# Rework of the chunked recurrence at the end of the kernel: first guess, chunk hand-over between passes, and staged batch-norm application

A Trainium2 kernel in raw Bass, reviewed for correctness before it was run.

## The reference

~~~python
import numpy as np
import jax
import jax.numpy as jnp
def _softmax(x, axis=-1):
    return jax.nn.softmax(x, axis=axis)
def _gelu(x):
    return jax.nn.gelu(x, approximate=True)
def _silu(x):
    return jax.nn.silu(x)
def _sigmoid(x):
    return jax.nn.sigmoid(x)
def _layernorm(x, axis=-1, eps=1e-05):
    m = jnp.mean(x, axis=axis, keepdims=True)
    v = jnp.var(x, axis=axis, keepdims=True)
    return (x - m) / jnp.sqrt(v + eps)
def _scatter_add(tgt, idx, src, axis=0):
    return tgt.at[idx].add(src)
def _segment_sum(src, seg, n):
    return jax.ops.segment_sum(src, seg, n)
kernel_name = 'mk_conv_attn_hybrid_d2_conv_nchw128_r2_a4537f'
def setup_inputs(seed: int=0):
    np.random.seed(seed)
    _w = jnp.asarray
    def _rec_inputs():
        import jax
        import jax.numpy as jnp
        _gk = jax.random.key(seed)
        x = -0.0005207 + 1.001 * jax.random.normal(jax.random.fold_in(_gk, 1), (4, 64, 32, 32), jnp.float32)
        return x
    x = _rec_inputs()
    def _L0_conv_setup():
        import jax, jax.numpy as jnp
        import numpy as np
        B, C, H, W = (4, 64, 32, 32)
        HEADS = 4
        HD = C // HEADS
        HIDDEN = 2 * C
        EPS = 1e-05
        def layernorm(x, w, b):
            mu = jnp.mean(x, axis=-1, keepdims=True)
            var = jnp.mean(jnp.square(x - mu), axis=-1, keepdims=True)
            return (x - mu) * jax.lax.rsqrt(var + EPS) * w + b
        key = jax.random.key(seed)
        ks = jax.random.split(key, 8)
        s = 0.02
        return {'x': jax.random.normal(ks[0], (B, C, H, W), dtype=jnp.float32), 'ln1_w': jnp.ones((C,), jnp.float32), 'ln1_b': jnp.zeros((C,), jnp.float32), 'qkv_w': jax.random.normal(ks[1], (3 * C, C), jnp.float32) * s, 'proj_w': jax.random.normal(ks[2], (C, C), jnp.float32) * s, 'proj_b': jnp.zeros((C,), jnp.float32), 'ln2_w': jnp.ones((C,), jnp.float32), 'ln2_b': jnp.zeros((C,), jnp.float32), 'fc1_w': jax.random.normal(ks[3], (HIDDEN, C), jnp.float32) * s, 'fc1_b': jnp.zeros((HIDDEN,), jnp.float32), 'fc2_w': jax.random.normal(ks[4], (C, HIDDEN), jnp.float32) * s, 'fc2_b': jnp.zeros((C,), jnp.float32)}
    _L0_conv_all = _L0_conv_setup()
    _L0_conv_in = {k: v for k, v in _L0_conv_all.items() if k in ('ln1_w', 'ln1_b', 'qkv_w', 'proj_w', 'proj_b', 'ln2_w', 'ln2_b', 'fc1_w', 'fc1_b', 'fc2_w', 'fc2_b')}
    del _L0_conv_all
    def _L1_attn_setup():
        import jax, jax.numpy as jnp
        import numpy as np
        EMB, HEADS, K = (64, 8, 32)
        key = jax.random.key(seed)
        ks = jax.random.split(key, 6)
        b, t, e, h = (2, 1024, EMB, HEADS)
        s = 1.0 / np.sqrt(e).astype(np.float32)
        x = jax.random.normal(ks[0], (b, t, e), jnp.float32)
        Wq = jax.random.normal(ks[1], (e * h, e), jnp.float32) * s
        Wk = jax.random.normal(ks[2], (e * h, e), jnp.float32) * s
        Wv = jax.random.normal(ks[3], (e * h, e), jnp.float32) * s
        Wu = jax.random.normal(ks[4], (e, h * e), jnp.float32) * (1.0 / np.sqrt(h * e).astype(np.float32))
        bu = jnp.zeros((e,), jnp.float32)
        return {'x': x, 'Wq': Wq, 'Wk': Wk, 'Wv': Wv, 'Wu': Wu, 'bu': bu}
    _L1_attn_all = _L1_attn_setup()
    _L1_attn_in = {k: v for k, v in _L1_attn_all.items() if k in ('Wq', 'Wk', 'Wv', 'Wu', 'bu')}
    del _L1_attn_all
    def _L1_ffn_setup():
        import jax, jax.numpy as jnp
        import numpy as np
        BN_EPS = 1e-05
        key = jax.random.key(seed)
        k1, k2, k3 = jax.random.split(key, 3)
        B, T, I, H = (32, 1024, 64, 64)
        x = jax.random.normal(k1, (B, T, I), dtype=jnp.float32)
        W = jax.random.normal(k2, (H, I), dtype=jnp.float32) * (1.0 / np.sqrt(I))
        V = jnp.linalg.qr(jax.random.normal(k3, (H, H), dtype=jnp.float32))[0]
        gamma = jnp.ones((H,), dtype=jnp.float32)
        beta = jnp.zeros((H,), dtype=jnp.float32)
        return {'x': x, 'W': W, 'V': V, 'gamma': gamma, 'beta': beta}
    _L1_ffn_all = _L1_ffn_setup()
    _L1_ffn_in = {k: v for k, v in _L1_ffn_all.items() if k in ('W', 'V', 'gamma', 'beta')}
    del _L1_ffn_all
    return {'x': x, 'L0_conv_ln1_w': _L0_conv_in['ln1_w'], 'L0_conv_ln1_b': _L0_conv_in['ln1_b'], 'L0_conv_qkv_w': _L0_conv_in['qkv_w'], 'L0_conv_proj_w': _L0_conv_in['proj_w'], 'L0_conv_proj_b': _L0_conv_in['proj_b'], 'L0_conv_ln2_w': _L0_conv_in['ln2_w'], 'L0_conv_ln2_b': _L0_conv_in['ln2_b'], 'L0_conv_fc1_w': _L0_conv_in['fc1_w'], 'L0_conv_fc1_b': _L0_conv_in['fc1_b'], 'L0_conv_fc2_w': _L0_conv_in['fc2_w'], 'L0_conv_fc2_b': _L0_conv_in['fc2_b'], 'L1_attn_Wq': _L1_attn_in['Wq'], 'L1_attn_Wk': _L1_attn_in['Wk'], 'L1_attn_Wv': _L1_attn_in['Wv'], 'L1_attn_Wu': _L1_attn_in['Wu'], 'L1_attn_bu': _L1_attn_in['bu'], 'L1_ffn_W': _L1_ffn_in['W'], 'L1_ffn_V': _L1_ffn_in['V'], 'L1_ffn_gamma': _L1_ffn_in['gamma'], 'L1_ffn_beta': _L1_ffn_in['beta']}
def reference(x, L0_conv_ln1_w, L0_conv_ln1_b, L0_conv_qkv_w, L0_conv_proj_w, L0_conv_proj_b, L0_conv_ln2_w, L0_conv_ln2_b, L0_conv_fc1_w, L0_conv_fc1_b, L0_conv_fc2_w, L0_conv_fc2_b, L1_attn_Wq, L1_attn_Wk, L1_attn_Wv, L1_attn_Wu, L1_attn_bu, L1_ffn_W, L1_ffn_V, L1_ffn_gamma, L1_ffn_beta):
    import jax
    import jax.numpy as jnp
    def _L0_conv_ref(x, ln1_w, ln1_b, qkv_w, proj_w, proj_b, ln2_w, ln2_b, fc1_w, fc1_b, fc2_w, fc2_b):
        import jax, jax.numpy as jnp
        import numpy as np
        B, C, H, W = (4, 64, 32, 32)
        HEADS = 4
        HD = C // HEADS
        HIDDEN = 2 * C
        EPS = 1e-05
        def layernorm(x, w, b):
            mu = jnp.mean(x, axis=-1, keepdims=True)
            var = jnp.mean(jnp.square(x - mu), axis=-1, keepdims=True)
            return (x - mu) * jax.lax.rsqrt(var + EPS) * w + b
        b, c, h, w = x.shape
        n = h * w
        x_ln = layernorm(jnp.transpose(x, (0, 2, 3, 1)), ln1_w, ln1_b)
        qkv = jnp.einsum('bhwc,oc->bohw', x_ln, qkv_w)
        q, k, v = jnp.split(qkv, 3, axis=1)
        q = q.reshape(b, HEADS, HD, n)
        k = k.reshape(b, HEADS, HD, n)
        v = v.reshape(b, HEADS, HD, n)
        scale = 1.0 / jnp.sqrt(jnp.float32(HD))
        scores = jnp.einsum('bhdn,bhdm->bhnm', q, k) * scale
        attn = jax.nn.softmax(scores, axis=-1)
        out = jnp.einsum('bhnm,bhdm->bhdn', attn, v)
        out = out.reshape(b, c, h, w)
        out = jnp.einsum('bchw,oc->bohw', out, proj_w) + proj_b[None, :, None, None]
        x = x + out
        x_ln2 = layernorm(jnp.transpose(x, (0, 2, 3, 1)), ln2_w, ln2_b)
        x_flat = x_ln2.reshape(b, n, c)
        hdn = jax.nn.gelu(jnp.einsum('bnc,oc->bno', x_flat, fc1_w) + fc1_b, approximate=False)
        x_mlp = jnp.einsum('bno,co->bnc', hdn, fc2_w) + fc2_b
        x_mlp = jnp.transpose(x_mlp.reshape(b, h, w, c), (0, 3, 1, 2))
        return x + x_mlp
    def _L1_attn_ref(x, Wq, Wk, Wv, Wu, bu):
        import jax, jax.numpy as jnp
        import numpy as np
        EMB, HEADS, K = (64, 8, 32)
        b, t, e = x.shape
        h, k = (HEADS, K)
        tp = t + k - 1
        scale = e ** 0.25
        xp = jnp.pad(x, ((0, 0), (k - 1, 0), (0, 0)))
        q = (x @ Wq.T).reshape(b, t, h, e) / scale
        kk = (xp @ Wk.T).reshape(b, tp, h, e) / scale
        v = (xp @ Wv.T).reshape(b, tp, h, e)
        idx = jnp.arange(t)[:, None] + jnp.arange(k)[None, :]
        kw = kk[:, idx]
        vw = v[:, idx]
        dot = jnp.einsum('bthe,btkhe->bthk', q, kw)
        attn = jax.nn.softmax(dot, axis=-1)
        out = jnp.einsum('bthk,btkhe->bthe', attn, vw)
        out = out.reshape(b, t, h * e)
        return out @ Wu.T + bu
    def _L1_ffn_ref(x, W, V, gamma, beta):
        import jax, jax.numpy as jnp
        import numpy as np
        BN_EPS = 1e-05
        B, T, H = (x.shape[0], x.shape[1], W.shape[0])
        Wx = jnp.einsum('bti,hi->bth', x, W)
        flat = Wx.reshape(B * T, H)
        mean = jnp.mean(flat, axis=0)
        var = jnp.var(flat, axis=0)
        Wx = ((flat - mean) * jax.lax.rsqrt(var + BN_EPS) * gamma + beta).reshape(B, T, H)
        Vt = V.T
        def step(yt, wx_t):
            yt = jax.nn.sigmoid(wx_t + yt @ Vt)
            return (yt, yt)
        y0 = jnp.zeros((B, H), dtype=Wx.dtype)
        _, ys = jax.lax.scan(step, y0, jnp.swapaxes(Wx, 0, 1))
        return jnp.swapaxes(ys, 0, 1)
    def _gn(v, G=32, eps=1e-05):
        B_, C_, H_, W_ = v.shape
        g = v.reshape(B_, G, C_ // G, H_, W_)
        m = jnp.mean(g, axis=(2, 3, 4), keepdims=True)
        s = jnp.var(g, axis=(2, 3, 4), keepdims=True)
        return ((g - m) / jnp.sqrt(s + eps)).reshape(v.shape)
    def _ln_c(v, eps=1e-06):
        m = jnp.mean(v, axis=1, keepdims=True)
        s = jnp.var(v, axis=1, keepdims=True)
        return (v - m) / jnp.sqrt(s + eps)
    def _ln_t(v, eps=1e-05):
        m = jnp.mean(v, axis=-1, keepdims=True)
        s = jnp.var(v, axis=-1, keepdims=True)
        return (v - m) / jnp.sqrt(s + eps)
    def _to_tokens(v):
        B_, C_, H_, W_ = v.shape
        return v.reshape(B_, C_, H_ * W_).transpose(0, 2, 1)
    def _from_tokens(t, like):
        B_, C_, H_, W_ = like.shape
        return t.transpose(0, 2, 1).reshape(B_, C_, H_, W_)
    x = _L0_conv_ref(x, L0_conv_ln1_w, L0_conv_ln1_b, L0_conv_qkv_w, L0_conv_proj_w, L0_conv_proj_b, L0_conv_ln2_w, L0_conv_ln2_b, L0_conv_fc1_w, L0_conv_fc1_b, L0_conv_fc2_w, L0_conv_fc2_b)
    t = _to_tokens(x)
    t = t + _L1_attn_ref(_ln_t(t), L1_attn_Wq, L1_attn_Wk, L1_attn_Wv, L1_attn_Wu, L1_attn_bu)
    t = t + _L1_ffn_ref(_ln_t(t), L1_ffn_W, L1_ffn_V, L1_ffn_gamma, L1_ffn_beta)
    x = _from_tokens(t, x)
    return x
_drawn_inputs = setup_inputs
def setup_inputs(seed=0):
    import zlib
    import numpy as np
    out = dict(_drawn_inputs(seed))
    spreads = {'L0_conv_ln1_w': (1.0, 0.6),
     'L0_conv_ln1_b': (0.0, 0.8),
     'L0_conv_proj_b': (0.0, 0.1),
     'L0_conv_ln2_w': (1.0, 0.6),
     'L0_conv_ln2_b': (0.0, 2.0),
     'L0_conv_fc1_b': (0.0, 0.57),
     'L0_conv_fc2_b': (0.0, 0.1),
     'L1_attn_bu': (0.0, 0.1),
     'L1_ffn_gamma': (1.0, 0.6),
     'L1_ffn_beta': (0.0, 0.507)}
    factors = {'L0_conv_qkv_w': 8.0, 'L0_conv_proj_w': 8.0, 'L0_conv_fc1_w': 3.204}
    for name, (base, spread) in spreads.items():
        noise = np.random.default_rng([zlib.crc32(name.encode()), seed]).standard_normal(out[name].shape)
        drawn = base * np.exp(spread * noise) if base else spread * noise
        out[name] = jnp.asarray(drawn.astype(out[name].dtype))
    for name, factor in factors.items():
        out[name] = (out[name] * factor).astype(out[name].dtype)
    return out
~~~

## The kernel before

This version passed the check below.

Parts that the change does not touch are left out, as marked.

~~~python
from contextlib import ExitStack
import concourse.bass as bass
from concourse import mybir
F32 = mybir.dt.float32
BF16 = mybir.dt.bfloat16
I32 = mybir.dt.int32
ALU = mybir.AluOpType
ACT = mybir.ActivationFunctionType
AX_X = mybir.AxisListType.X
P = 128
B, C, N = 4, 64, 1024
HALF = N // 2
H0 = 4
HD = C // H0
HP = P // H0
KT = N // P
PARTS = 3
RUNS = (((0, 0), (1, 1)), ((0, 1), (0, 2)), ((1, 0), (2, 0)))
TERMS = sum(len(r) for r in RUNS)
KQ = TERMS * HD
PART_OF_ROW = tuple(sum((tuple(term[q] for term in r) for r in RUNS), ()) for q in range(2))
QT = KT // 2
ROWS = H0 * QT
PIECES = ROWS * 2
UNITS = KT * 2
H1 = 8
W = 32
TQ = 4
TG = HALF // TQ
NG = P // (H1 * TQ)
GU = TG // NG
GK = W + TQ
BLOCKS = HALF // W
BK = 2 * W
BQ = H1 * W
PAD = W - 1
XW = HALF + W
WX_PARTS = B + 1
STAGES = 4
TOKS = 2
PAIRS = BLOCKS // 2
PPS = PAIRS // STAGES
PPT = PAIRS // TOKS
UPS = GU // STAGES
UPB = UPS // 2
RC = HALF // STAGES
GSEL = 2
UPG = GU // GSEL
UQ = NG * TQ
M1_ROWS = GSEL * PARTS * UPG
MASKED = -1e30
L = 8
CH = HALF // L
RUNNERS = 2
BR = B // RUNNERS
COLS = BR * CH
FIRSTS = (6, 0, 0)
WARM = sum(L - first for first in FIRSTS[:-1])
ALL_PASSES = 2 * CH
START_TOL = 2.0 ** -18
GRAM_LIMIT = 4.0
VECTORS = ["ln1_w", "ln1_b", "proj_b", "ln2_w", "ln2_b", "fc1_b", "fc2_b", "attn_b", "gamma", "beta"]
FIRST = {"mean_c": P, "center": P, "vectors": len(VECTORS), "eye": C, "wq": P, "wk": P, "wv": P}
REST = {"ident": P, "mean_all": P, "shift_half": P, "den_select": P, "window_mask": UPB * 2 * GK + P,
        "block_ones": C, "unit_tokens": P, "part_scale": 4, "wproj": C, "wproj_c": P, "wfc1": 2 * P, "wfc2": C, "w_in": P, "v_rec": P}
EARLY = {"w1q": H1 * C, "w1k": H1 * C, "w1v": H1 * C, "w1u": H1 * C, "unit_select": UPG * P}
def layernorm_stages(b, which, i=0):
    return [(n, b, which, i) for n in ("ln_mean", "ln_square", "ln_var", "ln_scale")]
def project_stages(b):
    return [*layernorm_stages(b, 1), ("project", b), ("split", b), ("project_v", b)]
def max_end(b, half):
    return [("max_neg", b, half), ("max_rows", b, half), ("max_parts", b, half)]
def mlp_stages(b):
    return [("den", b), ("den_exp", b), ("o_norm", b, 0), ("o_norm", b, 1), ("proj", b), *layernorm_stages(b, 2), ("fc1", b), ("fc2", b)]
UNIFY_CUT = 3
VALUES_AFTER = 4
MAX_EARLY = 4
def unify_parts(b):
    return 2 if b == B - 1 else 1
def out_stages(b, i):
    return [*layernorm_stages(b, 4, i), ("wx", b, i)]
def window_stages(b):
    out = [("keys", b), ("round", b)]
# ... lines 84 to 106 left out
MAX_AT = (
# ... lines 108 to 129 left out
LAYER_AT = (
# ... lines 131 to 141 left out
END_AT = (
    214, 216, 217, 217, 220, 221, 221, 222, 224, 227, 227, 229, 229, 231, 231,
)
UNIFY_AT = (
    275, 275, 275, 275, 277, 278, 278, 278, 278,
)
RELAY_AT = 3
# ... lines 149 to 157 left out
def order_of_stages():
# ... lines 159 to 175 left out
    for i, stage in enumerate([*main, None]):
        for passed in range(4):
            while done[1] < late and among[done[1]][1] <= 4 * i + passed:
                out.append(among[done[1]][0])
                done[1] += 1
            while done[0] < len(maxima) and maxima[done[0]][1] <= i:
                out.append(maxima[done[0]][0])
                done[0] += 1
                if passed < 3:
                    break
        if stage:
            out.append(stage)
    end = [*mlp_stages(B - 1), *layernorm_stages(B - 1, 3)]
    unify = [*(("unify", B - 1, h, 0) for h in range(0, H1, 2)), *out_stages(B - 1, 0)]
    return out + between(layer[late:], [(x, n - late) for x, n in zip(end, END_AT)], [(x, n - late) for x, n in zip(unify, UNIFY_AT)])
def build(nc, a, out):
    with ExitStack() as ctx:
        def sb(name, shape, dt=F32):
            return ctx.enter_context(nc.sbuf_tensor(name, shape, dt))
        def sem(name):
            return ctx.enter_context(nc.semaphore(name))
        pack = {n: sb("s_" + n, [P, sum(cols.values())]) for n, cols in (("first", FIRST), ("rest", REST))}
        zs = sb("zs", [P, TG * H1 * TQ])
        pack["early"] = zs[:, 0:sum(EARLY.values())]
        t = {}
        for which, cols in (("first", FIRST), ("rest", REST), ("early", EARLY)):
            at = 0
            for n, width in cols.items():
                t[n] = pack[which][:, at:at + width]
                at += width
        v = {n: t["vectors"][:, i:i + 1] for i, n in enumerate(VECTORS)}
        for n in ("w1q", "w1k", "w1v", "w1u"):
            t[n] = t[n].rearrange("p (h m) -> p h m", h=H1)
        t["wfc1"] = t["wfc1"].rearrange("p (a m) -> p a m", a=2)
        t["unit_select"] = t["unit_select"][0:M1_ROWS + UQ, :].rearrange("p (u m) -> p u m", u=UPG)
        eps = sb("eps", [P, 1])
        unit_sel = sb("unit_sel", [M1_ROWS + UQ, UPG, P], BF16)
        win_mask = sb("win_mask", [TQ, UPB * 2 * GK + P], BF16)
        abd = sb("abd", [P, H1, P])
        gbd = sb("gbd", [P, H1, P])
        zeros16 = abd[:, :, :].rearrange("p h m -> p (h m)").bitcast(BF16)
        ones16 = unit_sel[:, :, :].rearrange("p u m -> p (u m)")
        X = sb("X", [P, B, HALF])
        ln_d = sb("ln_d", [P, HALF])
        ln_q = sb("ln_q", [P, HALF])
        ln_l = sb("ln_l", [P, HALF])
        ln_r = sb("ln_r", [P, HALF])
        x_ln = sb("x_ln", [P, HALF])
        qk_bias = sb("qk_bias", [P, 2])
        v_bias = sb("v_bias", [P, 1])
        fc1_bias = sb("fc1_bias", [P, 1])
# ... lines 227 to 232 left out
        QX = [x[0:KQ + PARTS, :, :, :] for x in QX_all]
        KX = [x[0:KQ + PARTS, :, :, :] for x in KX_all]
        VT = [sb(f"VT{i}", [P, KT, H0, HP]) for i in range(2)]
# ... lines 236 to 271 left out
        x3 = sb("x3", [P, B, HALF])
        wx = sb("wx", [P, L, B, CH])
        ys = probs[:, 0, :, :].rearrange("p a n -> p (a n)").rearrange("p (s b c) -> p s b c", s=L, b=B)
        y0 = sb("y0", [P, B, CH])
        y0n, ydiff = (x[:, 0:B * CH].rearrange("p (b c) -> p b c", b=B) for x in (ln_q, ln_l))
        stat = sb("stat", [P, 16])
        bn_parts = sb("bn_parts", [P, WX_PARTS, 6])
        flag = sb("flag", [1, 2], I32)
        res = probs[:, 1, :, :]
        T = ctx.enter_context(nc.psum_tensor("T", [P, 3, 512], F32))
        O = ctx.enter_context(nc.psum_tensor("O", [P, 512], F32))
        R = ctx.enter_context(nc.psum_tensor("R", [P, 4, 512], F32))
        scratch = nc.dram_tensor("qk_scratch", [B, 2, 2, PARTS, HD, H0, HALF], BF16, kind="Internal").ap()
        names = """x0_in first_in x_in rest_in early_in fills pool_fills unit_sel_done abd_mm gbd_mm abd_done
            ln_ctr ln_sq ln_var ln_log ln_rstd ln_norm
            bias_mm bias_done fold_mm fold_done qk_mm v_mm qk_hi qk_rst qk_mid qk_lo qk_dram qk_in v_copied
            max_mm max_red negmax negmax_t mx_h mx_r mx_m mx_done shift_in
            st_mm exp_done pv_mm o_copied den_mm den_log rden_done den_prod rden_new o_normed proj_mm x1_done
            fc1_mm gelu_done fc2_mm x2_done
            xp_pad xbd_cast z_mm z_copied z_cast tok_mm tok_copied
            sel_zero sel_done lay_mm lay_in lay_in2
            sw_mm sw_max m1_rep m1_t m1_h m1_r m1_m m1_done
            s1_mm p1_exp den1_mm den1_log rden1_done pv1_mm y1_done fin_mm x3_even x3_done
            wx_mm wx_copied bn_part bn_own bn_mm bn_mean bn_shift bn_sq bn_var bn_log bn_rstd bn_a bn_b bn_done
            gram_mm gram_sum gram_share ydiff_m pre_mm y_done ends_mm y0_moved y0_done ydiff_a ydiff_b
            dmax_t flag_a flag_b xpre_mm xy_done xends_mm xy0_done res_done xres_done out_done""".split()
        g = {n: sem(n) for n in names}
        def half_rows(h):
            return slice(h * C, (h + 1) * C)
        def qk_rows(q, half):
            return half_rows(q ^ half)
        def bias_bank(half):
            return (R[:, 3, :], O[:, :])[half]
        timeline = order_of_stages()
        lns = [a for name, *a in timeline if name == "ln_mean"]
        def ln_no(b, which, i=0):
            return lns.index([b, which, i])
        def ln_cols(b, which, i):
            r0, r1 = unify_rounds(b, i) if which == 4 else (0, STAGES)
            return slice(r0 * RC, r1 * RC)
        def ln_in(b, which, i):
            return {1: X[:, b, :], 2: x1[:, :], 3: x2s[b % 2][:, :], 4: x3[:, b, :]}[which][:, ln_cols(b, which, i)]
        def apart(b, which=2):
            return b == B - 1 and which in (2, 3)
        def ln_bufs(b, which, i=0):
            return {n: x[:, ln_cols(b, which, i)] for n, x in (last_ln if apart(b, which) else own_ln).items()}
        def ln_bank(b, which, i, k):
            if apart(b, which):
                bank = T[:, k, :]
            elif which == 4 and i + 1 < unify_parts(b):
                bank = R[:, 3 - k, :]
            elif which == 4 and b == B - 1:
                bank = T[:, k, :]
            else:
                bank = R[:, k, :]
            return bank[:, ln_cols(b, which, i)]
        def chunks(b, i):
            c = ln_cols(b, 4, i)
# ... lines 330 to 342 left out
        LAID = 4 * H0 - 1
        QK_READS = sum(len(r) // len({term[q] for term in r}) for r in RUNS for q in range(2))
# ... lines 345 to 361 left out
        OWN, LENT = (0, 1, 2), (3, 6)
# ... lines 363 to 397 left out
        def rden1(b, r):
            return last_rden if b == B - 1 and r % 2 else rden[:, :, :]
        def rnn_bank(step, i):
            bank = (T[:, 0, :], T[:, 1, :], T[:, 2, :], R[:, 3, :])[2 * i + step % 2]
            return bank[:, 0:COLS].rearrange("p (b c) -> p b c", b=BR)
# ... lines 403 to 409 left out
        def _(sp):
# ... lines 411 to 414 left out
            load_x(0, 1, "x0_in")
            sp.dma_start(pack["first"][:], a["first"]).then_inc(g["first_in"], 16)
            sp.dma_start(pack["early"], a["early"]).then_inc(g["early_in"], 16)
            sp.dma_start(pack["rest"][:], a["rest"]).then_inc(g["rest_in"], 16)
            load_x(1, B, "x_in")
            def relayout(b):
# ... lines 421 to 431 left out
                for run_ in RUNS:
                    for q, dst in enumerate((QX[b % 2], KX[b % 2])):
                        parts = sorted({term[q] for term in run_})
                        p0, n = parts[0], len(parts)
                        for again in range(len(run_) // n):
                            at = row + again * HD
                            sp.dma_start(dst[at:at + n * HD, :, :, :].rearrange("p a h n -> p a (h n)"),
                                         scratch[b, :, q, p0:p0 + n].rearrange("a r d h n -> (r d) a (h n)")
                                         ).then_inc(g["qk_in"], 16)
                    row += len(run_) * HD
            def shift_rows(b, half):
                sp.wait_ge(g["mx_done"], 2 * b + half + 1)
# ... lines 444 to 447 left out
            def store():
                for half in range(2):
                    sp.dma_start(out[:, :, half * HALF:(half + 1) * HALF].rearrange("b c n -> c b n"),
                                 res[half_rows(half), :, :]).then_inc(g["out_done"], 16)
            sp.wait_ge(g["res_done"], 1)
            store()
            sp.wait_ge(g["out_done"], 32)
            sp.wait_ge(g["flag_b"], 1)
            moved = sp.value_load(flag[0:1, 0:1])
            with sp.If(moved):
                sp.wait_ge(g["xres_done"], 1)
                store()
                sp.wait_ge(g["out_done"], 64)
        @block.gpsimd
        def _(pool):
            nc.gpsimd.memset(eps[:], 1e-5).then_inc(g["pool_fills"], 1)
            nc.gpsimd.memset(sel, 0.0).then_inc(g["sel_zero"], 1)
            for i in range(2):
                nc.gpsimd.memset(VT[i][:], 0.0).then_inc(g["pool_fills"], 1)
            pool.wait_ge(g["pool_fills"], 3)
            for i in range(2):
                nc.gpsimd.memset(VT[i][:, :, :, HD:HD + 1], 1.0).then_inc(g["pool_fills"], 1)
            nc.gpsimd.memset(xp[:], 0.0)
            nc.gpsimd.memset(xbd16[:], 0.0)
            nc.gpsimd.memset(y0[:], 0.5).then_inc(g["pool_fills"], 1)
            for i in range(2):
                pool.wait_ge(g["pool_fills"], 6 + i)
                nc.gpsimd.memset(KX[i][KQ:KQ + PARTS, :, :, :], 1.0).then_inc(g["pool_fills"], 1)
        @block.tensor
        def _(pe):
            mm = nc.tensor.matmul
            def keep_clock(n, src=zeros16, bank=T[:, 2, :]):
                for _ in range(n):
                    mm(bank, src[:, 0:P], src[:, 0:512], start=True, stop=True)
            def ln_mean(b, which, i):
                if which == 1 and b >= 3:
                    pe.wait_ge(g["wx_copied"], b - 2)
                elif which == 1 and b:
                    pe.wait_ge(g["qk_rst"], 2 * b)
                    pe.wait_ge(g["x_in"], 32)
                    if b == 1:
                        pe.wait_ge(g["lay_in"], LAID)
                        pe.wait_ge(g["fold_done"], 3)
                    elif b == 2:
# ... lines 492 to 500 left out
            def ln_var(b, which, i):
                if which == 1 and b < 1:
                    keep_clock(5)
                if b == B - 1 and which in (3, 4) and i + 1 == (unify_parts(b) if which == 4 else 1):
                    keep_clock(5, ones16)
                pe.wait_ge(g["ln_sq"], ln_no(b, which, i) + 1)
# ... lines 507 to 644 left out
            def windows(b, r):
# ... lines 646 to 648 left out
                if b < B - 1:
                    pe.wait_ge(*((g["sw_max"], b * STAGES + r) if r else (g["tok_copied"], (b + 1) * TOKS)))
                elif r == 1:
                    pe.wait_ge(g["tok_copied"], (b + 1) * TOKS)
# ... lines 653 to 738 left out
            def products():
                pe.wait_ge(g["early_in"], 16)
                pe.wait_ge(g["rest_in"], 16)
                pe.wait_ge(g["pool_fills"], 8)
                pe.wait_ge(g["lay_in"], LAID)
                mm(R[:, 1, 0:1], t["wv"], v["ln1_b"], start=True, stop=True)
                mm(R[:, 1, 1:2], t["wfc1"][0:C, 0, :], v["ln2_b"][0:C, :], start=True, stop=True).then_inc(g["fold_mm"], 1)
                for h in range(H1):
                    for half in range(2):
                        last = mm(R[half_rows(half), 2, h * C:(h + 1) * C],
                                  t["w1q"][:, h, :], t["w1k"][:, h, :], start=True, stop=True)
                last.then_inc(g["abd_mm"], 1)
                for h in range(H1):
                    for half in range(2):
                        last = mm(O[half_rows(half), h * C:(h + 1) * C],
                                  t["w1v"][:, h, :], t["w1u"][:, h, :], start=True, stop=True)
                last.then_inc(g["gbd_mm"], 1)
                pe.wait_ge(g["fold_done"], 2)
                mm(R[:, 1, 2:3], t["wproj_c"], v_bias[:], start=True, stop=True).then_inc(g["fold_mm"], 1)
            pe.wait_ge(g["fills"], 1)
            keep_clock(7)
            pe.wait_ge(g["x0_in"], 32)
            pe.wait_ge(g["first_in"], 16)
            run({"products": products, "ln_mean": ln_mean, "ln_var": ln_var, "project": project, "project_v": project_v,
                 "relay": relay, "max_piece": max_piece, "max_rows": max_rows, "scores": scores, "values": values, "den": den, "proj": proj, "fc1": fc1, "fc2": fc2, "keys": keys,
                 "queries": queries, "tokens": tokens, "windows": windows, "win_rows": win_rows, "blk_scores": blk_scores,
                 "blk_den": blk_den, "blk_pv": blk_pv, "unify": unify, "wx": wx_})
            keep_clock(3, ones16, O[:, :])
            pe.wait_ge(g["wx_copied"], WX_PARTS)
            keep_clock(4, ones16, O[:, :])
            pe.wait_ge(g["bn_own"], 1)
            mm(R[:, 0, 0:2], t["mean_all"], stat[:, 0:2], start=True, stop=True).then_inc(g["bn_mm"], 1)
            mm(R[:, 2, 0:P], t["v_rec"], t["v_rec"], start=True, stop=True).then_inc(g["gram_mm"], 1)
            keep_clock(10, ones16, O[:, :])
            pe.wait_ge(g["bn_done"], 1)
            def rnn_step(step, first, i, done, at):
                n = at + (step - first) * RUNNERS + i
                bank = rnn_bank(step, i)
                prev = ys[:, step - 1] if step > first else y0
                mm(bank, t["ident"], wx[:, step, i * BR:(i + 1) * BR, :], start=True, stop=False)
                if step > first:
                    pe.wait_ge(done, n - RUNNERS + 1)
                return mm(bank, t["v_rec"], prev[:, i * BR:(i + 1) * BR, :], start=False, stop=True)
            at = 0
            for ps, first in enumerate(FIRSTS):
                if ps:
                    pe.wait_ge(g["y0_done"], ps)
                if ps == 1:
                    pe.wait_ge(g["bn_done"], 2)
                for step in range(first, L):
                    for i in range(RUNNERS):
                        rnn_step(step, first, i, g["y_done"], at).then_inc(g["pre_mm"], 1)
                at += (L - first) * RUNNERS
                pe.wait_ge(g["y_done"], at)
                mm(R[:, 0, 0:B], t["shift_half"], ys[:, L - 1, :, CH - 1], start=True, stop=True).then_inc(g["ends_mm"], 1)
            pe.wait_ge(g["ydiff_b"], 1)
            mm(R[0:1, 1, 0:P], stat[:, 12:13], t["ident"], start=True, stop=True).then_inc(g["dmax_t"], 1)
            pe.wait_ge(g["flag_b"], 1)
            moved = pe.value_load(flag[0:1, 0:1])
            with pe.If(moved):
                with pe.Fori(0, ALL_PASSES) as i:
                    for step in range(L):
                        for runner in range(RUNNERS):
                            rnn_step(step, 0, runner, g["xy_done"], i * (L * RUNNERS)).then_inc(g["xpre_mm"], 1)
                    pe.wait_ge(g["xy_done"], i * (L * RUNNERS) + L * RUNNERS)
                    mm(R[:, 0, 0:B], t["shift_half"], ys[:, L - 1, :, CH - 1], start=True, stop=True).then_inc(g["xends_mm"], 1)
                    pe.wait_ge(g["xy0_done"], i + 1)
        @block.scalar
        def _(act):
            A = nc.scalar.activation
            def ln_square(b, which, i):
                act.wait_ge(g["ln_ctr"], ln_no(b, which, i) + 1)
                A(ln_bufs(b, which, i)["ln_q"], ln_bank(b, which, i, 0), ACT.Square).then_inc(g["ln_sq"], 1)
            def ln_var(b, which, i):
                buf = ln_bufs(b, which, i)
                act.wait_ge(g["ln_var"], ln_no(b, which, i) + 1)
                A(buf["ln_l"], ln_bank(b, which, i, 1), ACT.Ln, bias=eps[:, 0:1]).then_inc(g["ln_log"], 1)
                act.wait_ge(g["ln_log"], ln_no(b, which, i) + 1)
                A(buf["ln_r"], buf["ln_l"], ACT.Exp, scale=-0.5).then_inc(g["ln_rstd"], 1)
            def project(b):
                if b == 1:
                    act.wait_ge(g["lay_mm"], 4 * H0)
                elif b:
                    act.wait_ge(g["qk_dram"], 64 * (b - 1))
                else:
                    act.wait_ge(g["bias_done"], 2)
                for half in range(2):
                    act.wait_ge(g["qk_mm"], 2 * b + half + 1)
                    A(hi_rows[:, half, :], R[:, half, :], ACT.Identity, bias=qk_bias[:, half:half + 1]).then_inc(g["qk_hi"], 1)
            def project_v(b):
                act.wait_ge(g["v_mm"], b + 1)
# ... lines 830 to 840 left out
            def scores(b, u, h):
# ... lines 842 to 844 left out
                act.wait_ge(g["st_mm"], H0 * n + h + 1)
                A(probs[:, u % 2, h, :], ring["scores", b, u, h], ACT.Exp, scale=HD ** -0.5).then_inc(g["exp_done"], 1)
            def den(b):
                act.wait_ge(g["den_mm"], b + 1)
                A(recip_bufs(b)[0], pair(b), ACT.Ln).then_inc(g["den_log"], 1)
            def den_exp(b):
                act.wait_ge(g["den_log"], b + 1)
                A(recip_bufs(b)[1], recip_bufs(b)[0], ACT.Exp, scale=-1.0).then_inc(g["rden_done"], 1)
            def fc1(b):
                act.wait_ge(g["fc1_mm"], b + 1)
                A(hid[:, :, :], pair(b), ACT.Gelu, bias=fc1_bias[:, 0:1]).then_inc(g["gelu_done"], 1)
                nc.scalar.preload_act_table_set("natural_log_exp_and_others")
            def queries(b, h):
# ... lines 858 to 865 left out
            def blk_den(b, r):
# ... lines 867 to 872 left out
                if r >= 2 or (r and b + 1 < B):
                    act.wait_ge(g["y1_done"], n - (b == B - 1))
                A(rden1(b, r), rlog[:, :, :], ACT.Exp, scale=-1.0).then_inc(g["rden1_done"], 1)
            def wx_(b, i):
                act.wait_ge(g["wx_mm"], b + 1 + i)
                A(wx[:, :, b, chunks(b, i)], wx_bank(b, i).rearrange("p (c s) -> p s c", s=L), ACT.Copy).then_inc(g["wx_copied"], 1)
            def products():
                act.wait_ge(g["fold_mm"], 1)
                A(v_bias[:], R[:, 1, 0:1], ACT.Copy).then_inc(g["fold_done"], 1)
                A(fc1_bias[:], R[:, 1, 1:2], ACT.Identity, bias=v["fc1_b"]).then_inc(g["fold_done"], 1)
                act.wait_ge(g["abd_mm"], 1)
                act.wait_ge(g["fills"], 2)
                for half in range(2):
                    A(abd[half_rows(half), :, half_rows(half)],
                      R[half_rows(half), 2, :].rearrange("p (h m) -> p h m", h=H1),
                      ACT.Copy, scale=0.125).then_inc(g["abd_done"], 1)
                act.wait_ge(g["gbd_mm"], 1)
                for half in range(2):
                    A(gbd[half_rows(half), :, half_rows(half)],
                      O[half_rows(half), :].rearrange("p (h m) -> p h m", h=H1),
                      ACT.Copy).then_inc(g["abd_done"], 1)
                act.wait_ge(g["fold_mm"], 2)
                A(proj_bias[:], R[:, 1, 2:3], ACT.Identity, bias=v["proj_b"]).then_inc(g["fold_done"], 1)
            act.wait_ge(g["pool_fills"], 5)
            nc.scalar.preload_act_table_set("natural_log_exp_and_others")
            act.wait_ge(g["sel_zero"], 1)
            act.wait_ge(g["first_in"], 16)
            for q in range(2):
                for i, r in enumerate(PART_OF_ROW[q]):
                    last = A(sel[:, q, r, i, :], t["eye"], ACT.Copy)
            last.then_inc(g["sel_done"], 1)
            run({"products": products, "relay": relay, "ln_square": ln_square, "ln_var": ln_var, "project": project, "project_v": project_v, "scores": scores, "den": den,
                 "den_exp": den_exp, "fc1": fc1, "queries": queries, "blk_scores": blk_scores, "blk_den": blk_den, "wx": wx_})
            act.wait_ge(g["bn_var"], 1)
            A(stat[:, 7:8], stat[:, 6:7], ACT.Ln, bias=eps[:, 0:1]).then_inc(g["bn_log"], 1)
            act.wait_ge(g["bn_log"], 1)
            A(stat[:, 8:9], stat[:, 7:8], ACT.Exp, scale=-0.5).then_inc(g["bn_rstd"], 1)
            nc.scalar.preload_act_table(ACT.Sigmoid)
            def states(step, i):
                return A(ys[:, step, i * BR:(i + 1) * BR, :], rnn_bank(step, i), ACT.Sigmoid)
            order = [(step, i) for first in FIRSTS for step in range(first, L) for i in range(RUNNERS)]
            for n, (step, i) in enumerate(order):
                act.wait_ge(g["pre_mm"], n + 1)
                states(step, i).then_inc(g["y_done"], 1)
            act.wait_ge(g["flag_b"], 1)
            moved = act.value_load(flag[0:1, 0:1])
            with act.If(moved):
                with act.Fori(0, ALL_PASSES) as i:
                    for step in range(L):
                        for runner in range(RUNNERS):
                            act.wait_ge(g["xpre_mm"], i * (L * RUNNERS) + step * RUNNERS + runner + 1)
                            states(step, runner).then_inc(g["xy_done"], 1)
        @block.vector
        def _(dve):
            TT, TS, STT = nc.vector.tensor_tensor, nc.vector.tensor_scalar, nc.vector.scalar_tensor_tensor
            def masks():
                dve.wait_ge(g["early_in"], 16)
                dve.wait_ge(g["rest_in"], 16)
                nc.vector.tensor_copy(win_mask[:], t["window_mask"][0:TQ, :])
                for gs in range(GSEL):
                    nc.vector.tensor_copy(m1_part[M1_ROWS:M1_ROWS + UQ, gs, :], t["unit_tokens"][M1_ROWS:M1_ROWS + UQ, :])
                nc.vector.tensor_copy(unit_sel[:], t["unit_select"]).then_inc(g["unit_sel_done"], 1)
            def ln_scale(b, which, i):
                buf = ln_bufs(b, which, i)
                dve.wait_ge(g["ln_rstd"], ln_no(b, which, i) + 1)
                if which == 3 and b:
                    dve.wait_ge(g["s1_mm"], STAGES * b)
                dst, centered = ln_dst(b, which, i), ln_bank(b, which, i, 0)
                if which < 3:
                    last = STT(dst, centered, v[f"ln{which}_w"], buf["ln_r"], ALU.mult, ALU.mult)
                else:
                    last = TT(dst, centered, buf["ln_r"], ALU.mult)
                last.then_inc(g["ln_norm"], 1)
            def project(b):
                if b:
                    dve.wait_ge(g["qk_lo"], b)
                else:
                    for half in range(2):
                        dve.wait_ge(g["bias_mm"], half + 1)
# ... lines 952 to 1001 left out
            def o_norm_(b, half):
# ... lines 1003 to 1005 left out
                _, first, step = (x[:, half, :] for x in recip_bufs(b))
                TT(step, pair(b)[:, half, :], first, ALU.mult).then_inc(g["den_prod"], 1)
                dve.wait_ge(g["den_prod"], n)
                STT(step, step, 2.0, first, ALU.subtract, ALU.mult, reverse0=True).then_inc(g["rden_new"], 1)
                dve.wait_ge(g["rden_new"], n)
                TT(o_norm[:, half, :], o_sb[:, half, :], step, ALU.mult).then_inc(g["o_normed"], 1)
# ... lines 1012 to 1048 left out
            def win_rows(b):
                dve.wait_ge(g["m1_t"], b + 1)
                ps = R[rows1, 0, 0:GSEL * P].rearrange("p (g n) -> p g n", g=GSEL)
                nc.vector.tensor_copy(m1_hi[:], ps).then_inc(g["m1_h"], 1)
                dve.wait_ge(g["m1_h"], b + 1)
                STT(m1_rest[:], m1_hi[:], t["part_scale"][rows1, 0:1], ps, ALU.mult, ALU.add).then_inc(g["m1_r"], 1)
            def win_parts(b):
                dve.wait_ge(g["m1_r"], b + 1)
# ... lines 1057 to 1068 left out
            def wx_part(b, i):
                dve.wait_ge(g["wx_copied"], b + 1 + i)
                nc.vector.bn_stats(bn_parts[:, b + i, :], wx[:, :, b, chunks(b, i)]).then_inc(g["bn_part"], 1)
            def unify(b, h0, i):
                if h0 + 2 < H1:
# ... lines 1074 to 1077 left out
                for half in range(2):
                    rows = half_rows(half)
                    STT(x3[rows, b, cols], unify_bank(b, i, half)[rows, cols], v["attn_b"][rows, :], x2s[b % 2][rows, cols],
                        ALU.add, ALU.add).then_inc(g["x3_even"], 1)
                for half in range(2):
                    rows = half_rows(half)
                    dve.wait_ge(g["x3_even"], 2 * (b + i) + half + 1)
                    last = TT(x3[rows, b, cols], x3[rows, b, cols], unify_bank(b, i, half)[half_rows(1 - half), cols], ALU.add)
                last.then_inc(g["x3_done"], 1)
            nc.vector.memset(abd[:], 0.0).then_inc(g["fills"], 1)
# ... lines 1088 to 1090 left out
            run({"masks": masks, "relay": relay, "ln_scale": ln_scale, "project": project, "split": split,
                 "o_norm": o_norm_, "round": round_keys, "wx": wx_part, "max_piece": max_piece, "max_neg": max_neg,
                 "max_rows": max_rows, "max_parts": max_parts, "values": values, "proj": proj, "fc2": fc2, "keys": keys,
                 "round_query": round_query, "tokens": tokens, "win_max": win_max, "win_rows": win_rows, "win_parts": win_parts,
                 "blk_out": blk_out, "unify": unify})
            dve.wait_ge(g["bn_part"], WX_PARTS)
            nc.vector.bn_aggr(stat[:, 0:2], bn_parts[:]).then_inc(g["bn_own"], 1)
            dve.wait_ge(g["bn_mm"], 1)
            TT(stat[:, 3:4], R[:, 0, 0:1], stat[:, 0:1], ALU.subtract).then_inc(g["bn_shift"], 1)
            TS(stat[:, 5:6], R[:, 0, 0:1], -1.0, None, ALU.mult).then_inc(g["bn_mean"], 1)
            dve.wait_ge(g["bn_shift"], 1)
            TT(stat[:, 4:5], stat[:, 3:4], stat[:, 3:4], ALU.mult).then_inc(g["bn_sq"], 1)
            dve.wait_ge(g["bn_sq"], 1)
            TT(stat[:, 6:7], R[:, 0, 1:2], stat[:, 4:5], ALU.add).then_inc(g["bn_var"], 1)
            dve.wait_ge(g["bn_rstd"], 1)
            TT(stat[:, 9:10], stat[:, 8:9], v["gamma"], ALU.mult).then_inc(g["bn_a"], 1)
            dve.wait_ge(g["bn_a"], 1)
            STT(stat[:, 10:11], stat[:, 5:6], stat[:, 9:10], v["beta"], ALU.mult, ALU.add).then_inc(g["bn_b"], 1)
            dve.wait_ge(g["bn_b"], 1)
            for steps in (wx[:, FIRSTS[0]:, :, :], wx[:, 0:FIRSTS[0], :, :]):
                flat = steps.rearrange("p s b c -> p (s b c)")
                TS(flat, flat, stat[:, 9:10], stat[:, 10:11], ALU.mult, ALU.add).then_inc(g["bn_done"], 1)
            def result(step):
                return TT(res[:].rearrange("p b (c s) -> p b c s", s=L)[:, :, :, step], ys[:, step],
                          x3[:].rearrange("p b (c s) -> p b c s", s=L)[:, :, :, step], ALU.add)
            def new_starts(dst, last_sem):
                nc.vector.tensor_copy(dst[:, :, 1:CH], ys[:, L - 1, :, 0:CH - 1])
                nc.vector.tensor_copy(dst[:, :, 0], R[:, 0, 0:B]).then_inc(last_sem, 1)
            dve.wait_ge(g["gram_mm"], 1)
            nc.vector.tensor_reduce(stat[:, 11:12], R[:, 2, 0:P], AX_X, ALU.add, apply_absolute_value=True).then_inc(g["gram_sum"], 1)
            dve.wait_ge(g["gram_sum"], 1)
            TS(stat[:, 14:15], stat[:, 11:12], 1.0 / GRAM_LIMIT, None, ALU.mult).then_inc(g["gram_share"], 1)
            for ps in range(1, len(FIRSTS)):
                dve.wait_ge(g["ends_mm"], ps)
                new_starts(y0, g["y0_done"])
            for step in range(L):
                dve.wait_ge(g["y_done"], (WARM + step + 1) * RUNNERS)
                last = result(step)
            last.then_inc(g["res_done"], 1)
            dve.wait_ge(g["ends_mm"], len(FIRSTS))
            new_starts(y0n, g["y0_moved"])
            dve.wait_ge(g["y0_moved"], 1)
            TT(ydiff[:], y0n[:], y0[:], ALU.subtract).then_inc(g["ydiff_a"], 1)
            dve.wait_ge(g["ydiff_a"], 1)
            nc.vector.tensor_reduce(stat[:, 15:16], ydiff[:].rearrange("p b c -> p (b c)"), AX_X, ALU.max,
                                    apply_absolute_value=True).then_inc(g["ydiff_m"], 1)
            dve.wait_ge(g["ydiff_m"], 1)
            STT(stat[:, 12:13], stat[:, 15:16], 1.0 / START_TOL, stat[:, 14:15], ALU.mult, ALU.max).then_inc(g["ydiff_b"], 1)
            dve.wait_ge(g["dmax_t"], 1)
            nc.vector.tensor_reduce(stat[0:1, 13:14], R[0:1, 1, 0:P], AX_X, ALU.max).then_inc(g["flag_a"], 1)
            dve.wait_ge(g["flag_a"], 1)
            TS(flag[0:1, 0:1], stat[0:1, 13:14], 1.0, None, ALU.is_gt)
            nc.vector.tensor_copy(y0[:], y0n[:]).then_inc(g["flag_b"], 1)
            dve.wait_ge(g["flag_b"], 1)
            moved = dve.value_load(flag[0:1, 0:1])
            with dve.If(moved):
                with dve.Fori(0, ALL_PASSES) as i:
                    dve.wait_ge(g["xends_mm"], i + 1)
                    new_starts(y0, g["xy0_done"])
                dve.wait_ge(g["out_done"], 32)
                for step in range(L):
                    last = result(step)
                last.then_inc(g["xres_done"], 1)
def kernel(**inputs):
# ... lines 1155 to 1168 left out
    arr["eye"] = np.tile(np.eye(C, dtype=f), (2, 1))
# ... lines 1170 to 1176 left out
    for q in range(TQ):
        arr["window_mask"][q, :UPB * 2 * GK] = np.tile(np.where((k >= q) & (k - q < W), 0.0, MASKED), UPB * 2)
# ... lines 1179 to 1226 left out
    for n in arrays:
        aps[n] = nc.dram_tensor(n, arrays[n].shape, mybir.dt.from_np(arrays[n].dtype), kind="ExternalInput").ap()
    out = nc.dram_tensor("result", (B, C, N), F32, kind="ExternalOutput").ap()
# ... lines 1230 to 1233 left out
~~~

## The change

The recurrence over 1024 tokens runs as 128 chunks of eight steps whose start states are refined from pass to pass. The change replaces the two-step warm-up from 0.5 with a direct guess, the sigmoid of the normalised input at each chunk's last step, computed by the scalar engine with batch-norm scale and bias folded in. A pass now starts straight from the previous pass's end states: one matmul takes the shifted chunks and a small one with `v_cross` carries the end of the first half into the second. This keeps the vector engine off the path between passes, and the batch norm is applied in four pieces so that step 0 can begin early.

~~~diff
--- before.py
+++ after.py
@@ -53,10 +53,11 @@
 CH = HALF // L
 RUNNERS = 2
 BR = B // RUNNERS
 COLS = BR * CH
-FIRSTS = (6, 0, 0)
-WARM = sum(L - first for first in FIRSTS[:-1])
+PASSES = 2
+WARM = 1 + (PASSES - 1) * L
+NORM_CUTS = (0, 1, 3, L - 1, L)
 ALL_PASSES = 2 * CH
 START_TOL = 2.0 ** -18
 GRAM_LIMIT = 4.0
 VECTORS = ["ln1_w", "ln1_b", "proj_b", "ln2_w", "ln2_b", "fc1_b", "fc2_b", "attn_b", "gamma", "beta"]
@@ -207,8 +208,9 @@
         for n in ("w1q", "w1k", "w1v", "w1u"):
             t[n] = t[n].rearrange("p (h m) -> p h m", h=H1)
         t["wfc1"] = t["wfc1"].rearrange("p (a m) -> p a m", a=2)
         t["unit_select"] = t["unit_select"][0:M1_ROWS + UQ, :].rearrange("p (u m) -> p u m", u=UPG)
+        v_cross = t["unit_tokens"]
         eps = sb("eps", [P, 1])
         unit_sel = sb("unit_sel", [M1_ROWS + UQ, UPG, P], BF16)
         win_mask = sb("win_mask", [TQ, UPB * 2 * GK + P], BF16)
         abd = sb("abd", [P, H1, P])
@@ -292,9 +294,9 @@
             sel_zero sel_done lay_mm lay_in lay_in2
             sw_mm sw_max m1_rep m1_t m1_h m1_r m1_m m1_done
             s1_mm p1_exp den1_mm den1_log rden1_done pv1_mm y1_done fin_mm x3_even x3_done
             wx_mm wx_copied bn_part bn_own bn_mm bn_mean bn_shift bn_sq bn_var bn_log bn_rstd bn_a bn_b bn_done
-            gram_mm gram_sum gram_share ydiff_m pre_mm y_done ends_mm y0_moved y0_done ydiff_a ydiff_b
+            cross_zero cross_done gram_mm gram_sum gram_share ydiff_m pre_mm y_done ends_mm y0_moved y0_done ydiff_a ydiff_b
             dmax_t flag_a flag_b xpre_mm xy_done xends_mm xy0_done res_done xres_done out_done""".split()
         g = {n: sem(n) for n in names}
         def half_rows(h):
             return slice(h * C, (h + 1) * C)
@@ -467,13 +469,17 @@
             pool.wait_ge(g["pool_fills"], 3)
             for i in range(2):
                 nc.gpsimd.memset(VT[i][:, :, :, HD:HD + 1], 1.0).then_inc(g["pool_fills"], 1)
             nc.gpsimd.memset(xp[:], 0.0)
-            nc.gpsimd.memset(xbd16[:], 0.0)
-            nc.gpsimd.memset(y0[:], 0.5).then_inc(g["pool_fills"], 1)
+            nc.gpsimd.memset(xbd16[:], 0.0).then_inc(g["pool_fills"], 1)
             for i in range(2):
                 pool.wait_ge(g["pool_fills"], 6 + i)
                 nc.gpsimd.memset(KX[i][KQ:KQ + PARTS, :, :, :], 1.0).then_inc(g["pool_fills"], 1)
+            pool.wait_ge(g["pool_fills"], 8)
+            pool.wait_ge(g["unit_sel_done"], 1)
+            nc.gpsimd.memset(v_cross, 0.0).then_inc(g["cross_zero"], 1)
+            pool.wait_ge(g["cross_zero"], 1)
+            nc.gpsimd.tensor_copy(v_cross[half_rows(0), half_rows(1)], t["v_rec"][half_rows(0), half_rows(0)]).then_inc(g["cross_done"], 1)
         @block.tensor
         def _(pe):
             mm = nc.tensor.matmul
             def keep_clock(n, src=zeros16, bank=T[:, 2, :]):
@@ -769,38 +775,45 @@
             pe.wait_ge(g["bn_own"], 1)
             mm(R[:, 0, 0:2], t["mean_all"], stat[:, 0:2], start=True, stop=True).then_inc(g["bn_mm"], 1)
             mm(R[:, 2, 0:P], t["v_rec"], t["v_rec"], start=True, stop=True).then_inc(g["gram_mm"], 1)
             keep_clock(10, ones16, O[:, :])
-            pe.wait_ge(g["bn_done"], 1)
-            def rnn_step(step, first, i, done, at):
-                n = at + (step - first) * RUNNERS + i
+            def rnn_step(step, i, done, n):
                 bank = rnn_bank(step, i)
-                prev = ys[:, step - 1] if step > first else y0
+                prev = ys[:, step - 1] if step else y0
                 mm(bank, t["ident"], wx[:, step, i * BR:(i + 1) * BR, :], start=True, stop=False)
-                if step > first:
-                    pe.wait_ge(done, n - RUNNERS + 1)
+                if n is not None:
+                    pe.wait_ge(done, n)
                 return mm(bank, t["v_rec"], prev[:, i * BR:(i + 1) * BR, :], start=False, stop=True)
-            at = 0
-            for ps, first in enumerate(FIRSTS):
-                if ps:
-                    pe.wait_ge(g["y0_done"], ps)
-                if ps == 1:
-                    pe.wait_ge(g["bn_done"], 2)
-                for step in range(first, L):
+            def rnn_start(i, n):
+                bank, ends = rnn_bank(0, i), ys[:, L - 1, i * BR:(i + 1) * BR, :]
+                pe.wait_ge(g["y_done"], n)
+                mm(bank[:, :, 1:CH], t["v_rec"], ends[:, :, 0:CH - 1], start=True, stop=False)
+                mm(bank[:, :, 0], v_cross, ends[:, :, CH - 1], start=False, stop=False)
+                return mm(bank, t["ident"], wx[:, 0, i * BR:(i + 1) * BR, :], start=False, stop=True)
+            pe.wait_ge(g["cross_done"], 1)
+            for ps in range(PASSES):
+                for step in range(L):
+                    if ps == 0 and step in NORM_CUTS:
+                        pe.wait_ge(g["bn_done"], NORM_CUTS.index(step) + 1)
                     for i in range(RUNNERS):
-                        rnn_step(step, first, i, g["y_done"], at).then_inc(g["pre_mm"], 1)
-                at += (L - first) * RUNNERS
-                pe.wait_ge(g["y_done"], at)
-                mm(R[:, 0, 0:B], t["shift_half"], ys[:, L - 1, :, CH - 1], start=True, stop=True).then_inc(g["ends_mm"], 1)
+                        n = (ps * L + step) * RUNNERS + i + 1
+                        last = rnn_step(step, i, g["y_done"], n) if step else rnn_start(i, n)
+                        last.then_inc(g["pre_mm"], 1)
+                    if ps and step == 0:
+                        mm(R[:, 0, 0:B], t["shift_half"], ys[:, L - 1, :, CH - 1], start=True, stop=True).then_inc(g["ends_mm"], 1)
+            pe.wait_ge(g["y_done"], (1 + PASSES * L) * RUNNERS)
+            pe.wait_ge(g["y0_done"], 1)
+            mm(R[:, 0, 0:B], t["shift_half"], ys[:, L - 1, :, CH - 1], start=True, stop=True).then_inc(g["ends_mm"], 1)
             pe.wait_ge(g["ydiff_b"], 1)
             mm(R[0:1, 1, 0:P], stat[:, 12:13], t["ident"], start=True, stop=True).then_inc(g["dmax_t"], 1)
             pe.wait_ge(g["flag_b"], 1)
             moved = pe.value_load(flag[0:1, 0:1])
             with pe.If(moved):
                 with pe.Fori(0, ALL_PASSES) as i:
                     for step in range(L):
                         for runner in range(RUNNERS):
-                            rnn_step(step, 0, runner, g["xy_done"], i * (L * RUNNERS)).then_inc(g["xpre_mm"], 1)
+                            n = i * (L * RUNNERS) + (step - 1) * RUNNERS + runner + 1 if step else None
+                            rnn_step(step, runner, g["xy_done"], n).then_inc(g["xpre_mm"], 1)
                     pe.wait_ge(g["xy_done"], i * (L * RUNNERS) + L * RUNNERS)
                     mm(R[:, 0, 0:B], t["shift_half"], ys[:, L - 1, :, CH - 1], start=True, stop=True).then_inc(g["xends_mm"], 1)
                     pe.wait_ge(g["xy0_done"], i + 1)
         @block.scalar
@@ -909,12 +922,19 @@
             A(stat[:, 8:9], stat[:, 7:8], ACT.Exp, scale=-0.5).then_inc(g["bn_rstd"], 1)
             nc.scalar.preload_act_table(ACT.Sigmoid)
             def states(step, i):
                 return A(ys[:, step, i * BR:(i + 1) * BR, :], rnn_bank(step, i), ACT.Sigmoid)
-            order = [(step, i) for first in FIRSTS for step in range(first, L) for i in range(RUNNERS)]
-            for n, (step, i) in enumerate(order):
-                act.wait_ge(g["pre_mm"], n + 1)
-                states(step, i).then_inc(g["y_done"], 1)
+            act.wait_ge(g["bn_b"], 1)
+            for i in range(RUNNERS):
+                cols = slice(i * BR, (i + 1) * BR)
+                A(ys[:, L - 1, cols, :], wx[:, L - 1, cols, :], ACT.Sigmoid, scale=stat[:, 9:10], bias=stat[:, 10:11]).then_inc(g["y_done"], 1)
+            for ps in range(PASSES):
+                for step in range(L):
+                    if ps and step == L - 1:
+                        act.wait_ge(g["y0_done"], 1)
+                    for i in range(RUNNERS):
+                        act.wait_ge(g["pre_mm"], (ps * L + step) * RUNNERS + i + 1)
+                        states(step, i).then_inc(g["y_done"], 1)
             act.wait_ge(g["flag_b"], 1)
             moved = act.value_load(flag[0:1, 0:1])
             with act.If(moved):
                 with act.Fori(0, ALL_PASSES) as i:
@@ -1106,10 +1126,12 @@
             TT(stat[:, 9:10], stat[:, 8:9], v["gamma"], ALU.mult).then_inc(g["bn_a"], 1)
             dve.wait_ge(g["bn_a"], 1)
             STT(stat[:, 10:11], stat[:, 5:6], stat[:, 9:10], v["beta"], ALU.mult, ALU.add).then_inc(g["bn_b"], 1)
             dve.wait_ge(g["bn_b"], 1)
-            for steps in (wx[:, FIRSTS[0]:, :, :], wx[:, 0:FIRSTS[0], :, :]):
-                flat = steps.rearrange("p s b c -> p (s b c)")
+            for first, end in zip(NORM_CUTS, NORM_CUTS[1:]):
+                if end == L:
+                    dve.wait_ge(g["y_done"], RUNNERS)
+                flat = wx[:, first:end, :, :].rearrange("p s b c -> p (s b c)")
                 TS(flat, flat, stat[:, 9:10], stat[:, 10:11], ALU.mult, ALU.add).then_inc(g["bn_done"], 1)
             def result(step):
                 return TT(res[:].rearrange("p b (c s) -> p b c s", s=L)[:, :, :, step], ys[:, step],
                           x3[:].rearrange("p b (c s) -> p b c s", s=L)[:, :, :, step], ALU.add)
@@ -1119,16 +1141,15 @@
             dve.wait_ge(g["gram_mm"], 1)
             nc.vector.tensor_reduce(stat[:, 11:12], R[:, 2, 0:P], AX_X, ALU.add, apply_absolute_value=True).then_inc(g["gram_sum"], 1)
             dve.wait_ge(g["gram_sum"], 1)
             TS(stat[:, 14:15], stat[:, 11:12], 1.0 / GRAM_LIMIT, None, ALU.mult).then_inc(g["gram_share"], 1)
-            for ps in range(1, len(FIRSTS)):
-                dve.wait_ge(g["ends_mm"], ps)
-                new_starts(y0, g["y0_done"])
+            dve.wait_ge(g["ends_mm"], 1)
+            new_starts(y0, g["y0_done"])
             for step in range(L):
                 dve.wait_ge(g["y_done"], (WARM + step + 1) * RUNNERS)
                 last = result(step)
             last.then_inc(g["res_done"], 1)
-            dve.wait_ge(g["ends_mm"], len(FIRSTS))
+            dve.wait_ge(g["ends_mm"], 2)
             new_starts(y0n, g["y0_moved"])
             dve.wait_ge(g["y0_moved"], 1)
             TT(ydiff[:], y0n[:], y0[:], ALU.subtract).then_inc(g["ydiff_a"], 1)
             dve.wait_ge(g["ydiff_a"], 1)
~~~

## The check

The check is the build for the chip, then a run in the instruction-level simulator with its race detector on. The run must end, and the outputs must be finite and agree with the reference within bounds. The ways it can end:

A. it passes
B. a data race: two accesses to the same memory (SBUF, PSUM or DRAM) that nothing orders, a PSUM bank conflict among them
C. a semaphore race: a wait that different increments can meet, or an increment or clear that is not ordered with a wait and can change what the wait sees
D. deadlock or hang: instructions wait on each other for ever, whether the build finds the cycle, the simulator stops, or the run times out
E. NaN or inf turns up in an output or on the way
F. wrong values: finite, but they differ from the reference by more than the check allows
G. a read of memory that was never written or still holds another tile's data, or an access out of bounds
H. the build refuses the kernel: no space, an operand or instruction that the hardware rules do not allow, or a check of the builder such as low-precision accumulation
I. the chip stops the program with an error

## The review, before the run

Constants: L=8, CH=64, RUNNERS=2, BR=2, PASSES=2, WARM=9, NORM_CUTS=(0,1,3,7,8).

**`y_done` and `pre_mm`.** The scalar engine makes two guess increments, then 32 states, 34 in all.
- State (ps, step, i) brings `y_done` to 2+(8ps+step)·2+i+1. PE's wait before a step is (8ps+step)·2+i+1, which is exactly the previous state of that runner.
- At step 0 of pass 0 that wait is i+1, the guess. At step 0 of pass 1 it is 17+i, state 7 of pass 0.
- Result waits are (10+step)·2, ending at 34. The final PE wait is (1+16)·2=34.
- `pre_mm` uses the same index on both sides.

**`bn_done`.** The vector engine increments it four times. PE waits for 1, 2, 3, 4 at steps 0, 1, 3, 7, matching the slices [0,1), [1,3), [3,7), [7,8). The guess reads raw `wx[:, L - 1]` and the last slice normalises it in place, but only after `dve.wait_ge(g["y_done"], RUNNERS)`. The guess needs only `bn_b`, so no cycle forms.

**`ys` against its earlier use.** `ys` aliases `probs[:, 0]`, and the scalar engine now writes `ys[:, 7]` before any recurrence matmul. The last attention readers on PE precede the final `wx_mm`, on which this engine has waited. `bn_b` covers the vector engine. PE's later work (`keep_clock`, mean, Gram) does not read `probs`.

**`ys[:, 7]` across passes.** Pass 1 overwrites it at step 7. `rnn_start` and the first ends matmul precede that step's `pre_mm` in PE order. The vector engine's copy in `new_starts(y0, ...)` is covered by `act.wait_ge(g["y0_done"], 1)`. That copy needs only `ends_mm` 1, issued at step 0 of pass 1, so it cannot deadlock.

**PSUM.** Runner 0 alternates T0/T1 and runner 1 alternates T2/R3.
- In `rnn_step` the identity matmul is issued before its wait. PE's wait one step earlier already proved state step−2 finished, so the bank is free. At step 1 of pass 1, `rnn_start` waited for state 7, the last reader of T1/R3.
- R0 holds the batch mean, then ends 1, then ends 2. The mean reads precede `bn_done`; the second ends matmul waits for `y0_done`.

**Accumulation in `rnn_start`.** This place deserves the least trust. The first matmul has `start=True` on columns 1..63 and 65..127 and clears the written-bits of the whole bank. The `v_cross` matmul then hits columns 0 and 64 with bits clear and overwrites. The identity matmul finds all 128 columns set and adds. This agrees with the Trainium skill's page "PSUM — Partial Sum Buffer": a non-first matmul adds where the bit is set and overwrites where it is clear. No other group is open in that bank, and shapes agree: 2×63, 2, 2×64.

**`v_cross`.** It reuses `t["unit_tokens"]`, whose visible reader is the copy into `m1_part` in `masks`. The pool waits for `unit_sel_done`, incremented by a later vector instruction, which also implies `rest_in` for `v_rec`. Zeroing precedes the block copy through `cross_zero`, and PE waits for `cross_done`. The block sits at rows of half 0, columns of half 1, so half 1 receives V·y of half 0's last chunk and half 0's first chunk gets zero, the true initial state. An omitted second reader of `unit_tokens` that nothing orders with the overwrite would be a race; nothing shown suggests one.

**`pool_fills`.** The sixth increment moves from the `y0` memset to the `xbd16` memset; the total stays 8. `y0` is fully written by `new_starts` before any read.

**Operands.** Per-partition scale and bias are legal on an activation, per the skill's "ScalarE: Activation LUTs". No new SBUF is allocated.

**Numerics.** The sigmoid's slope is at most 1/4 and V is orthogonal. A guess error near 0.11 per element, shrinking about 0.2 per step over eight steps, leaves roughly 3e-7, with a tail near 1e-6. START_TOL is 3.8e-6, so the fallback should not fire, and pass 1 is accurate.

**Fallback.** Its rewritten wait, i·16+(step−1)·2+runner+1, equals the old expression, and step 0 reads `y0` after `flag_b`.

Chances: A 0.89, B 0.04, C 0.01, D 0.01, E 0.005, F 0.02, G 0.005, H 0.015, I 0.005.

Forecast: A

## The result

The version passed the check. It also gave the right result on a Trainium2 chip.

## Which parts matter

Each of these was run through the same check:

- the change without its part at lines 471 to 476 (from `nc.gpsimd.memset(xbd16[:], 0.0)`) of the kernel before: deadlocked ("DeadlockException: Deadlock detected! / simulate(): machine quiescent with 29 timeline(s) still parked — deadlock: /   core 0 I-136: parked on SemWait { wait: SyncWait { sync_type: semaphore, id: 219, ant_name: Some("res_done"), wait_mode: sem_ge_imm, wait_value: Some(1), wait_reg: None }, receive_overhead_ns: 0 }")

## Why

The version passed the check and also gave the right result on a Trainium2 chip. One run with a part left out bears on why.

**`v_cross` and its producer.** The run without the part at lines 471 to 476 puts the old Pool code back, with the `y0` memset and its increment. It drops the zeroing of `v_cross`, the block copy and the only increment of `cross_done`. In code order, PE's `pe.wait_ge(g["cross_done"], 1)` stands before the whole pass loop, and the increment stands at the end of the Pool block. Without that increment PE issues no recurrence matmul.

By the code, the other engines then stop in turn:
- The scalar engine makes its two guesses and stops at `pre_mm` 1.
- The vector engine finishes the four `bn_done` slices and the Gram sum and stops at `ends_mm` 1, so `res_done` never comes.
- The store queue waits for `res_done` 1. This is the one wait the tool message prints, three steps away from the missing increment.

`pool_fills` is not the cause, since it still reaches 8 with the old lines back.

**Reuse of `unit_tokens`.** The slice is overwritten only after `pool.wait_ge(g["unit_sel_done"], 1)`. That increment is on a vector instruction later than the copies into `m1_part`. Overwriting earlier would race with those copies (not run). The pass with the race detector on also speaks against another, unordered reader.

**Two hand-overs at step L - 1, in `wx` and in `ys`.**
- The guess reads raw `wx[:, L - 1]` and applies scale and bias itself. The slice ending at L waits with `dve.wait_ge(g["y_done"], RUNNERS)` before it normalises in place. Without the wait the guess could read normalised data and scale it twice (not run).
- In pass 1, step 7 overwrites the end states that `new_starts(y0, g["y0_done"])` is copying. `act.wait_ge(g["y0_done"], 1)` holds it back. The copy needs only `ends_mm` 1, issued after step 0 of pass 1, so the wait can be met.

**Accumulation in `rnn_start`.** Only the first matmul has `start=True`. The Trainium skill's page "PSUM — Partial Sum Buffer" says that such a matmul clears the written-bits of the whole bank on the quadrants it writes, and that later ones overwrite where a bit is clear and add where it is set. So `v_cross` overwrites columns 0 and 64, and the identity matmul adds on all 128. By that page, with `start=True` on the `v_cross` matmul, the bits of the other 126 columns would be cleared on a chip and the identity matmul would overwrite V·y there (not run).

**Counts.** Two guesses and 32 states make 34. PE's last `y_done` wait is (1 + PASSES·L)·RUNNERS = 34, and the last result waits for (9 + 7 + 1)·2 = 34. PE's wait (8·ps + step)·2 + i + 1 names exactly the same runner's previous state, or its guess at step 0 of pass 0.

**Not settled.** No run shows whether the fallback under `moved` fired. Since it stores the output again, a pass fits either case. The two ordering slips and the flag slip above were not run.

## On a chip

The simulator's pass left open whether the chip's written-bits behave as `rnn_start` needs and whether the ordering holds at real timings; the page "PSUM — Partial Sum Buffer" reports the bit behaviour as measured on trn2. A chip run is reported with the right result, but nothing shown says how often it ran or whether the fallback was taken.

## The review in hindsight

The forecast was right. What decided it was working the semaphores out with numbers (34 `y_done` increments, the same-runner wait, four `bn_done` slices) and following the bits of one bank through the three matmuls of `rnn_start`. It also named "PE waits for `cross_done`", the edge whose missing producer hangs the run with the part left out.

One step is weaker than it reads: "leaves roughly 3e-7, with a tail near 1e-6 ... so the fallback should not fire". That uses a typical shrink of 0.2 per step. The strict bound of 1/4 per step gives 0.25^8, about 1.5e-5. For a vector of 64 elements with error 0.11 each, of norm about 0.9, the bound is about 1.3e-5, above START_TOL of 3.8e-6. The estimate is plausible but not a proof, and no run shows which way the flag went. The forecast did not need it, because the review had also checked the fallback's rewritten waits.

## What to carry to other kernels

When a change adds a wait on a new semaphore, find what increments it and check that everything before those increments can finish. When the producer is missing, the wait the tool prints may lie several engines downstream, as `res_done` did here.
When several matmuls build pieces in one PSUM bank and a later one adds onto them, a clear of the written-bits after the first piece turns that add into an overwrite on the earlier pieces in the quadrants the clearing matmul writes. Follow the bits column by column, since the clear covers the whole bank on the quadrants written.
